# A change to a kernel

A Trainium2 kernel in raw Bass. Each change is traced through the code before it is run; then its result is given, and at the end why.

## The inputs

From the reference program:

~~~python
kernel_name = 'mk_gnn_preln_d2_gnn_r16_1deaf7'
~~~

The reference program's inputs, by name, type and shape:

~~~text
x: float32 [6250, 256]
src: int32 [100000]
dst: int32 [100000]
L0_gnn_Wp1: float32 [256, 256]
L0_gnn_bp1: float32 [256]
L0_gnn_Wm1: float32 [256, 512]
L0_gnn_bm1: float32 [256]
L0_gnn_Wm2: float32 [256, 512]
L0_gnn_bm2: float32 [256]
L0_gnn_Wm3: float32 [256, 512]
L0_gnn_bm3: float32 [256]
L0_gnn_ln2_g: float32 [256]
L0_gnn_ln2_b: float32 [256]
L0_gnn_ln3_g: float32 [256]
L0_gnn_ln3_b: float32 [256]
L1_gnn_Wq: float32 [256, 256]
L1_gnn_bq: float32 [256]
L1_gnn_Wk: float32 [256, 256]
L1_gnn_bk: float32 [256]
L1_gnn_Wv: float32 [256, 256]
L1_gnn_bv: float32 [256]
L1_gnn_Wo: float32 [256, 256]
L1_gnn_bo: float32 [256]
~~~

## The kernel

This version passes the check below. Parts that the changes do not touch are left out, as marked.

~~~python
from contextlib import ExitStack
import concourse.bass as bass
from concourse import mybir
F32, BF16, I32, I16 = mybir.dt.float32, mybir.dt.bfloat16, mybir.dt.int32, mybir.dt.int16
ALU, ACT, AX = mybir.AluOpType, mybir.ActivationFunctionType, mybir.AxisListType
P = 128
D = 256
KC = D // P
HEADS = 8
HD = D // HEADS
EPS = 1e-5
NEG = -1e30
FAR = 1_000_000.0
ACC = D + HEADS
KV = 2 * D
STATE = ACC + HEADS
SLOT = 4
# ... lines 18 to 23 stand in the diff
LEVELS = COLS + P.bit_length() - 1
NODES = 8192
class Count:
    def __init__(self, sem, start=0):
        self.sem, self.base = sem, start
    def of(self, i, u, per=UN):
        return self.base + (i * per + (u + 1))
    def close(self, n):
        self.base += n
class Chain:
    def __init__(self, eng, sem):
        self.eng, self.sem, self.base = eng, sem, 0
    def inc(self, ins):
        ins.then_inc(self.sem, 1)
        self.base += 1
        return self.base
    def link(self, ins):
        self.eng.wait_ge(self.sem, self.inc(ins))
def staged(eng, steps, un, stages):
    stages = [(delay, stage, rest[0] if rest else steps) for delay, stage, *rest in stages]
    turns = -(-max(delay + count for delay, _, count in stages) // un)
    def turn(i, active):
        for u in range(un):
            started = []
            for delay, stage, count in stages:
# ... lines 49 to 51 left out
                parts = stage(i + d, uu)
# ... lines 53 to 58 left out
def gnn_kernel(nc, x, src, dst, wp1, bp1, wm1, bm1, wm2, bm2, wm3, bm3, g2, b2, g3, b3,
               wq, bq, wk, bk, wv, bv, wo, bo, out):
    N, E = x.shape[0], src.shape[0]
# ... lines 62 to 64 left out
    NB = -(-(-(-E // P)) // J)
    NB = -(-NB // UB) * UB
    CH = NB * J
    LASTE = E - (P - 1) * CH
    EMPTY = P * CH
    PAD = NT * P - 1
    RP = -(-(-(-(E + (SLOT - 1) * N) // SLOT)) // P)
    NBA = -(-(-(-RP // R)) // UB) * UB
    RP = NBA * R
    SL = RP * SLOT
    NOROW = P * RP
    assert 0 < TAIL < P and 0 < LASTE < CH and PAD >= N
    tab = nc.dram_tensor("tab", [NT * P, D], F32, kind="Internal").ap()
    hist = nc.dram_tensor("hist", [EMPTY + 1, D], F32, kind="Internal").ap()
# ... lines 79 to 90 left out
        return bass.AP(tensor=v.tensor, offset=v.offset, ap=[[0, n], [1, v.shape[0]]])
    with ExitStack() as top:
# ... lines 93 to 95 left out
        def sb(stack, name, shape, dt=F32):
            names[name] = names.get(name, 0) + 1
            return stack.enter_context(nc.sbuf_tensor(f"{name}_{names[name]}", shape, dt))
        def sem(name):
            return top.enter_context(nc.semaphore(name))
        X = sb(top, "X", [P, NT, D])
        src_ix = sb(top, "src_ix", [P, CH + 2 * J], I32)
        dst_ix = sb(top, "dst_ix", [P, max(CH + 2 * J, SL + UB * R * SLOT)], I32)
        reset = sb(top, "reset", [P, CH])
        row_reset = sb(top, "row_reset", [P, RP])
        row_node = sb(top, "row_node", [P, RP + UB * R], I32)
# ... lines 107 to 116 stand in the diff
        stat = sb(top, "stat", [P, UN, 6])
        mv = sb(top, "mv", [P, UN, 2])
        sd = sb(top, "sd", [P, UN])
        rstd = sb(top, "rstd", [P, NT])
        nmr = sb(top, "nmr", [P, NT])
        rows_upto = sb(top, "rows_upto", [P, NT])
        rows_own = sb(top, "rows_own", [P, NT])
        trio = top.enter_context(nc.psum_tensor("trio", [P, 3 * 512], F32))
        wide = top.enter_context(nc.psum_tensor("wide", [P, 3 * 512], F32))
        tail = top.enter_context(nc.psum_tensor("tail", [P, 2 * 512], F32))
        bank = [t[:, n * 512:(n + 1) * 512] for t in (trio, wide) for n in range(3)] + [tail[:, n * 512:(n + 1) * 512] for n in range(2)]
        bank = bank[0:3] + [bank[6]] + bank[3:6] + [bank[7]]
# ... lines 129 to 131 left out
        s_misc = Count(sem("s_misc"))
# ... lines 133 to 144 left out
        c_eix, c_batch, c_w, c_e = (Count(sem(n)) for n in ("c_eix", "c_batch", "c_w", "c_e"))
        s_held = {"vector": sem("s_held_v"), "pool": sem("s_held_p")}
        s_pe = Count(sem("s_pe"))
        s_dve = Count(sem("s_dve"))
        chain = Chain(nc.vector, sem("chain"))
# ... lines 150 to 166 left out
        ones = sb(top, "ones", [P, P])
        keys_of = {w: nc.dram_tensor(f"keys{w}", [P * w + 2], I32, kind="Internal").ap() for w in (CH, RP)}
        with scope() as st0:
            zrow = sb(st0, "zrow", [1, D + STATE])
            pad2 = sb(st0, "pad2", [1, 2], I32)
            with block() as blk:
                @blk.gpsimd
                def _(g):
                    g.memset(ident[:, :], 0.0).then_inc(s_const, 1)
                    g.memset(ones[:, :], 1.0).then_inc(s_const, 1)
                    g.memset(src_ix[:, :], PAD).then_inc(s_const, 1)
                    g.memset(row_node[:, :], PAD).then_inc(s_const, 1)
                    g.memset(dst_ix[:, :], PAD).then_inc(s_const, 1)
# ... lines 180 to 188 left out
                def _(sp):
                    for c in counts:
                        sp.sem_inc(c.sem, UN)
                    sp.dma_start(X[:, 0:NT - 1, :], x[0:(NT - 1) * P, :].rearrange("(t p) f -> p t f", p=P)).then_inc(s_load, 16)
                    sp.wait_ge(s_const, 11)
                    full = (P - 1) * CH
                    for dest, v in ((src_ix, src), (dst_ix, dst)):
                        sp.dma_start(dest[0:P - 1, 0:CH], v[0:full].rearrange("(p j) -> p j", j=CH)).then_inc(s_load, 16)
                        sp.dma_start(dest[P - 1:P, 0:LASTE], v[full:E].rearrange("(p j) -> p j", p=1)).then_inc(s_load, 16)
                    sp.dma_start(X[0:TAIL, NT - 1, :], x[(NT - 1) * P:N, :]).then_inc(s_load, 16)
                    sp.dma_start(hist[EMPTY:EMPTY + 1, :], zrow[:, 0:D]).then_inc(s_load, 16)
                    sp.dma_start(ahist[NOROW:NOROW + 1, :], zrow[:, D:D + STATE]).then_inc(s_load, 16)
                    for w, keys in keys_of.items():
                        sp.dma_start(keys[0:1].rearrange("(a b) -> a b", a=1), pad2[:, 0:1]).then_inc(s_load, 16)
                        sp.dma_start(keys[P * w + 1:P * w + 2].rearrange("(a b) -> a b", a=1), pad2[:, 1:2]).then_inc(s_load, 16)
# ... lines 204 to 222 stand in the diff
                g.iota(self.jpi[:, :], [[1, self.chains], [self.chains, self.CH // self.chains]], base=0, channel_multiplier=0).then_inc(s_const, 1)
                g.iota(self.first_i[:, :], [[0, 1]], base=0, channel_multiplier=self.CH).then_inc(s_const, 1)
            def sync(self, sp):
                CH, keys = self.CH, keys_of[self.CH]
                sp.dma_start(keys[1:P * CH + 1].rearrange("(p j) -> p j", j=CH), self.order[:, 0:CH]).then_inc(s_misc2.sem, 16)
                sp.wait_ge(s_misc2.sem, s_misc2.base + 16)
# ... lines 229 to 237 stand in the diff
                chain.inc(v.tensor_copy(self.firstf[:, :], self.first_i[:, :]))
                v.wait_ge(s_misc2.sem, s_misc2.base + 32)
                chain.link(v.tensor_copy(nearf[:, :], self.near[:, :]))
                chain.link(v.tensor_tensor(neq[:, :], nearf[:, 0:CH + 1], nearf[:, 1:CH + 2], ALU.not_equal))
                chain.inc(v.tensor_scalar(self.reset[:, :], neq[:, 0:CH], NEG, None, ALU.mult))
                chain.link(v.tensor_scalar(jp[:, :], jp[:, :], FAR, None, ALU.add))
# ... lines 244 to 268 stand in the diff
                at = chain.inc(v.bn_stats(stat[:, u, :], of_y(i, u)))
                yield
                hold(v, "vector", chain.sem, at)
                v.bn_aggr(mv[:, u, :], stat[:, u, :]).then_inc(c_stat.sem, 1)
            def recip(i, u):
                v.wait_ge(c_sd.sem, c_sd.of(i, u))
                tile = bass.ds(i * UN + u, 1)
                at = chain.inc(v.reciprocal(rstd[:, tile], sd[:, u:u + 1]))
                yield
                v.wait_ge(chain.sem, at)
# ... lines 279 to 284 left out
        def project(weights, emit, stores, store_sp, per_out, now, later, begin=None, shuffle=None):
            loaded = s_misc2.base + 16 * len(now)
            with scope() as st, block() as blk:
                h, hT = ring(st, "h"), ring(st, "hT")
                @blk.vector
                def _(v):
# ... lines 291 to 300 left out
                    stages = [(0, stats), (2, recip), (7, finish)]
                    if shuffle:
                        def first(i, u):
                            v.wait_ge(s_misc2.sem, loaded)
                            shuffle(v)
                            v.sem_inc(s_dve.sem, 1)
# ... lines 307 to 322 left out
                def _(pe):
# ... lines 324 to 337 left out
                    if shuffle:
                        pe.wait_ge(s_dve.sem, s_dve.base + 1)
# ... lines 340 to 361 left out
        def max_pass(G, side, tiles, marks=None):
            with block() as blk:
                @blk.gpsimd
                def _(g):
                    if marks:
                        marks.pool(g)
                    side.start_pool(g)
                    def gather(i, b):
                        g.wait_ge(c_eix.sem, c_eix.of(i, b, UB))
                        g.wait_ge(s_hs[b].sem, s_hs[b].base + i * 16)
                        for k in range(J):
                            g.indirect_dma_start(G[b][:, k, :], None, tab, bass.IndirectOffsetOnAxis(ix[:, b, k:k + 1], 0)).then_inc(s_eg[b].sem, 16)
# ... lines 374 to 412 stand in the diff
                    if marks:
                        marks.sync(sp)
                    side.sync(sp)
                    def store(i, b):
                        sp.wait_ge(c_batch.sem, c_batch.of(i, b, UB))
                        sp.dma_start(hist_p[:, bass.ds((i * UB + b) * J, J), :], G[b][:, :, :]).then_inc(s_hs[b].sem, 16)
                    staged(sp, NB, UB, tiles.sync(sp) + [(0, store)])
                    for b in range(UB):
# ... lines 421 to 434 stand in the diff
                s_hs[b].close(NB // UB * 16)
            if marks:
                marks.close()
            side.close()
            tiles.close()
        class LayerInput:
            def __init__(self, st, w, bias, from_x, to_x=None):
                self.w, self.bias, self.from_x, self.to_x = w, bias, from_x, to_x
                self.h, self.hT = sb(st, "h", [P, UB, D]), sb(st, "hT", [P, D])
                self.turned, self.product = bank[7][:, 0:D], bank[7][:, D:2 * D]
# ... lines 445 to 451 left out
            def scalar(self, a):
                def relu(i, b):
                    a.wait_ge(c_T.sem, c_T.of(i - 1, b, UB))
                    a.activation(self.h[:, b, :], X[:, i * UB + b, :], ACT.Relu, bias=nmr[:, bass.ds(i * UB + b, 1)],
                                 scale=rstd[:, bass.ds(i * UB + b, 1)]).then_inc(c_h.sem, 1)
                def evac(i, b):
                    a.wait_ge(c_T.sem, c_T.of(i, b, UB))
                    a.activation(self.hT[:, :], self.turned, ACT.Copy).then_inc(c_hT.sem, 1)
                return [(0, relu, NT)] if self.from_x else [], (0, evac, NT)
            def sync(self, sp):
                def load(i, b):
                    sp.wait_ge(c_T.sem, c_T.of(i - 1, b, UB))
                    sp.dma_start(self.h[:, b, :], tab_t[bass.ds(i * UB + b, 1), :, :].rearrange("a p f -> p (a f)")).then_inc(s_tile[b].sem, 16)
# ... lines 465 to 481 left out
            def close(self):
                for c in (c_T, c_hT, c_mm, c_keep):
                    c.close(NT)
                if self.from_x:
                    c_h.close(NT)
                else:
                    for b in range(UB):
                        s_tile[b].close(len(range(b, NT, UB)) * 16)
        def is_first(i, b, k=0, first=1):
            return isinstance(i, int) and i * UB + b < first and k == 0
        def times(i, b, per, k=None):
            return i * (UB * per) + (b * per + (per if k is None else k))
        class Sort:
            def __init__(self, st):
# ... lines 496 to 499 left out
                self.perm = sb(st, "perm", [P, 2 * (LEVELS - COLS) - 1, P])
# ... lines 501 to 503 left out
                self.before = sb(st, "before", [NT, P])
# ... lines 505 to 507 left out
                for k in range(1, LEVELS + 1):
                    for j in range(k - COLS - 1, -1, -1):
                        self.plan.append(("cross", k, j, q, made, swaps))
                        q, made, swaps = 1 - q, made + 1, swaps + 1
# ... lines 512 to 514 left out
                    for s in range(min(k, COLS) - 1, -1, -1):
# ... lines 516 to 518 left out
                        if after is None:
                            q, made = 0, made + 2
# ... lines 521 to 532 left out
            def step(self, v, n, slot, second):
# ... lines 534 to 625 left out
                def stage(i, b):
                    e = self.entry(i * UB + b, second)
                    if e[0] == "cross":
                        k, j, q, made, swaps = e[1:]
                        pe.wait_ge(self.perms, self.perms_all)
                        pe.wait_ge(self.ready, made)
                        by = self.perm[:, j if j == k - COLS - 1 else LEVELS - COLS + j, :]
                        for c in range(0, W, 512):
                            m = pe.matmul(self.swapped[:, c:c + 512], by, self.full[q][:, c:c + 512], start=True, stop=True)
                        m.then_inc(self.swaps, 1)
# ... lines 636 to 638 left out
                    def stage(i, b):
                        self.step(v, i * UB + b, at, second)
# ... lines 641 to 649 left out
                self.hot = sb(st, "hot", [P, sum(sizes)], BF16)
# ... lines 651 to 675 left out
                    def stage(i, b):
                        n = i * UB + b
                        if n >= UB:
                            v.wait_ge(self.mm, n - UB + 1)
                        v.tensor_tensor(to[b][:, :, :, :].rearrange("p k l e -> p (k l) e"), self.iota[:, None, 0:width].to_broadcast([P, 2 * J, width]),
                                        key[:, n * J:(n + 1) * J, :].rearrange("p k l -> p (k l)")[:, :, None].to_broadcast([P, 2 * J, width]),
                                        ALU.is_equal).then_inc(self.oh, 1)
# ... lines 683 to 691 left out
            def tensor(self, pe, turn_tile, multiply_tile):
                def count(i, b):
                    n = i * UB + b
                    pe.wait_ge(self.oh, 2 * n + 2)
                    for k in range(J):
                        m = pe.matmul(self.sums, self.low[b][:, k, :, :], self.high[b][:, k, :, :], start=(n == 0 and k == 0),
                                      stop=(n == NB - 1 and k == J - 1), skip_group_check=True)
                    m.then_inc(self.mm, 1)
                return [(0, self.sort.swap(pe, False)), turn_tile, (0, count), multiply_tile]
            def scalar(self, a, evac):
                return [evac]
            def close(self):
                pass
        class Sorting:
            KEEP_AT = 4
            def __init__(self, sort):
                self.sort = sort
# ... lines 709 to 718 left out
            def tensor(self, pe, turn_tile, multiply_tile):
                return [(0, self.sort.swap(pe, True)), turn_tile, multiply_tile]
            def scalar(self, a, evac):
                return [evac]
            def close(self):
                pass
# ... lines 725 to 727 left out
            def __init__(self, st, sort):
                self.sort = sort
                self.window, self.ti = (sb(st, n, [P, SL], I32) for n in ("window", "ti"))
                self.a, self.b = (sb(st, n, [P, SL]) for n in ("a", "b"))
                self.c = sort.full[1][:, 0:SL]
                self.moved = sb(st, "moved", [P, W // 2 + SL])
                self.first = sb(st, "first", [P, 1])
                self.own_i, self.own, self.at = sb(st, "own_i", [P, 1], I32), sb(st, "own", [P, 1]), sb(st, "at", [P, 1], I32)
                self.value, self.iota = trio[:, 0:SL], wide[:, 0:SL]
                self.looked, self.found, self.stored, self.taken = (sem("spread_" + n) for n in ("looked", "found", "stored", "taken"))
                self.const0 = const_base[0]
                const_base[0] += 2
                self.need = 0
# ... lines 741 to 752 left out
                def stage(i, b):
                    n = i * UB + b
                    if n == self.LOOK:
                        g.wait_ge(self.sort.table, 16)
                        g.indirect_dma_start(self.first[:, :], None, before_row, bass.IndirectOffsetOnAxis(row_node[:, 0:1], 0)).then_inc(self.looked, 16)
                    if n == self.TAKE:
                        g.wait_ge(self.stored, 16)
                        g.wait_ge(self.found, 1)
                        g.indirect_dma_start(self.window[:, :], None, in_order, bass.IndirectOffsetOnAxis(self.at[:, 0:1], 0)).then_inc(self.taken, 16)
# ... lines 762 to 769 left out
                    def stage(i, b):
                        q = 2 * (i * UB + b - self.BEGIN) + at
                        if q < 0:
                            return
                        if q < 16:
                            self.aim(v, q)
                        elif q < 16 + 4 * COLS:
                            self.move(v, (q - 16) % 4, COLS - 1 - (q - 16) // 4)
                        elif q < 18 + 4 * COLS:
                            self.put(v, q - 16 - 4 * COLS)
# ... lines 780 to 838 left out
            def tensor(self, pe, turn_tile, multiply_tile):
                return [turn_tile, multiply_tile]
            def scalar(self, a, evac):
                return [evac]
            def close(self):
                pass
        def divide(v, a, by, quot, rest, ti, tf):
            chain.link(v.tensor_scalar(tf, a, 1.0 / by, None, ALU.mult))
            chain.link(v.tensor_copy(ti, tf))
            chain.link(v.tensor_copy(quot, ti))
            chain.link(v.scalar_tensor_tensor(out=rest, in0=quot, scalar=-float(by), in1=a, op0=ALU.mult, op1=ALU.add))
            for op, bound, step in ((ALU.is_lt, 0.0, -1.0), (ALU.is_ge, float(by), 1.0)):
                chain.link(v.tensor_scalar(tf, rest, bound, step, op, ALU.mult))
                chain.link(v.tensor_tensor(quot, quot, tf, ALU.add))
                chain.link(v.scalar_tensor_tensor(out=rest, in0=tf, scalar=-float(by), in1=rest, op0=ALU.mult, op1=ALU.add))
        class RowNodes:
            def __init__(self, space):
                parts, start = [], 0
                for size in (RP, RP, UN * P, UN * P, UN * RP, 2 * RP):
                    parts.append(space[:, start:start + size])
                    start += size
                self.iota, self.all1, eq, gt, ge, ti = parts
                self.eq, self.gt, self.ge = (x.rearrange("p (u e) -> p u e", u=UN) for x in (eq, gt, ge))
                self.ti = ti.bitcast(I32)
                self.made, self.mm = Count(sem("node_made"), 0), Count(sem("node_mm"), 0)
                self.total = bank[7][:, 0:RP]
                self.const0 = const_base[0]
                const_base[0] += 1
# ... lines 867 to 881 left out
            def tensor(self, pe):
                def count(i, u):
                    pe.wait_ge(self.made.sem, self.made.base + (i * (UN * 3) + (u + 1) * 3))
                    first = isinstance(i, int) and i * UN + u == 0
                    pe.matmul(self.total, self.gt[:, u, :], self.all1, start=first, stop=True, skip_group_check=True)
                    pe.matmul(self.total, self.eq[:, u, :], self.ge[:, u, :], start=False, stop=True,
                              skip_group_check=True).then_inc(self.mm.sem, 1)
                return [(1, count)]
# ... lines 890 to 892 left out
        def find_rows(degrees, sort):
            HIGH, LOW = degrees.HIGH, degrees.LOW
            with ExitStack() as st, block() as blk:
                space, parts, start = degrees.hot[:, :].bitcast(F32), [], 0
# ... lines 897 to 900 left out
                ti, tot, cum, stepped = ti.bitcast(I32), sets[0:3], sets[3:6], sets[6:10]
# ... lines 902 to 908 left out
                def _(pe):
# ... lines 910 to 913 left out
                    pe.wait_ge(s_dve.sem, s_dve.base + 2)
# ... lines 915 to 917 left out
                    m.then_inc(s_pe.sem, 1)
                    pe.wait_ge(s_dve.sem, s_dve.base + 3)
                    pe.transpose(bank[7][0:NT, 0:P], cum[2], ident[:, :]).then_inc(s_pe.sem, 1)
                @blk.vector
                def _(v):
                    chain.link(v.tensor_copy(sums, degrees.sums))
                    v.sem_inc(s_dve.sem, 1)
                    v.wait_ge(s_pe.sem, s_pe.base + 1)
# ... lines 926 to 936 left out
                    chain.link(v.tensor_copy(rows_own[:, :], ti))
                    v.sem_inc(s_dve.sem, 1)
                    v.wait_ge(s_pe.sem, s_pe.base + 2)
                    for k, (own, none, dest) in enumerate(((by_dst, EMPTY, node_ix), (rows_own[:, :], NOROW, node_ix2), (by_src, 0, None))):
                        c, t = cum[k], tot[k]
                        chain.link(v.tensor_copy(t, bank[2 * k + 1][:, 0:NT]))
                        chain.link(v.tensor_tensor_scan(c, ones[:, 0:NT], t, 0.0, ALU.mult, ALU.add))
                        chain.link(v.tensor_tensor(c, c, t, ALU.subtract))
                        chain.link(v.tensor_tensor(c, bank[2 * k][:, 0:NT], c, ALU.add))
                        if dest is None:
                            chain.link(v.tensor_tensor(c, c, by_src, ALU.subtract))
                            continue
                        if k:
# ... lines 950 to 961 stand in the diff
                        chain.link(v.tensor_copy(dest[:, :], c))
                    chain.link(v.tensor_tensor(has, rows_own[:, :], rows_upto[:, :], ALU.subtract))
                    chain.link(v.scalar_tensor_tensor(out=cum[2], in0=has, scalar=float(SLOT), in1=cum[2], op0=ALU.mult, op1=ALU.add))
                    v.sem_inc(s_dve.sem, 1)
                    divide(v, rows_upto[:, :], RP, end_row[:, :], end_col[:, :], ti, has)
                    v.wait_ge(s_pe.sem, s_pe.base + 3)
                    chain.link(v.tensor_copy(sort.before[:, :], bank[7][0:NT, 0:P]))
                    v.sem_inc(s_dve.sem, 1)
                @blk.sync
                def _(sp):
                    sp.wait_ge(s_dve.sem, s_dve.base + 4)
# ... lines 973 to 1019 stand in the diff
                if nodes:
                    nodes.pool(g)
                def gather(i, u):
                    g.wait_ge(c_ix.sem, c_ix.of(i, u))
                    g.wait_ge(c_T.sem, c_T.of(i - 1, u))
                    g.indirect_dma_start(pool[:, u, 0:width], None, table, bass.IndirectOffsetOnAxis(nix[:, u:u + 1], 0)).then_inc(s_gat[u].sem, 16)
                staged(g, NT, UN, [(0, gather)])
        def place_ix(v, rows_of):
            def stage(i, u):
                v.wait_ge(s_gat[u].sem, s_gat[u].base + i * 16)
                v.tensor_copy(nix[:, u:u + 1], rows_of[:, bass.ds(i * UN + u, 1)]).then_inc(c_ix.sem, 1)
            return stage
        def combine(G, U, w, gain, bias, to_table, beside=None):
            residual = gain is not None
            with scope() as st, block() as blk:
# ... lines 1035 to 1045 left out
                def _(v):
# ... lines 1047 to 1059 left out
                    def scale(i, u):
                        v.wait_ge(c_z.sem, c_z.of(i, u))
                        at = chain.inc(v.tensor_tensor(o[:, u, :], o[:, u, :], gain[:, :], ALU.mult))
# ... lines 1063 to 1068 left out
                    stages = [(0, place_ix(v, node_ix)), (5, join)]
# ... lines 1070 to 1138 left out
        def attention_pass(st, state, empty):
# ... lines 1140 to 1160 left out
            with block() as blk:
# ... lines 1162 to 1171 left out
                def _(v):
                    def place(b, n):
                        if n < NBA:
                            v.tensor_copy(ix[:, b, 0:R * SLOT].rearrange("p (e r) -> p r e", r=R), of_slot[:, :, n, :]).then_inc(c_eix.sem, 1)
                            v.tensor_copy(ix[:, b, R * SLOT:R * SLOT + R], of_row[:, :, n]).then_inc(c_eix.sem, 1)
# ... lines 1177 to 1230 left out
                def _(sp):
                    def store(i, b):
                        sp.wait_ge(c_batch.sem, c_batch.of(i, b, UB))
                        sp.dma_start(ahist_p[:, bass.ds((i * UB + b) * R, R), :], state[b][:, :, :]).then_inc(s_hs[b].sem, 16)
                    staged(sp, NBA, UB, [(0, store)])
                    for b in range(UB):
                        sp.wait_ge(s_hs[b].sem, s_hs[b].base + (NBA // UB) * 16)
# ... lines 1238 to 1244 left out
        def carry_attention(state):
            last = state[UB - 1]
            G8 = P // HEADS
            ALL = P * R
            with ExitStack() as st, block() as blk:
                wide_z = sb(st, "wide_z", [P, 2, R, G8, HEADS])
                mc = sb(st, "mc", [P, ALL + 1])
                ar = sb(st, "ar", [P, 2, ALL])
                part = sb(st, "part", [P, 3, ALL])
                sc = sb(st, "sc", [P, 3, ALL + 1])
                found = sb(st, "found", [P, R, STATE])
                top_m = sb(st, "top_m", [P, R, HEADS])
# ... lines 1257 to 1262 stand in the diff
                    return ap.rearrange("p (n r) -> p r n", r=R)
                @blk.tensor
                def _(pe):
                    pe.wait_ge(s_dve.sem, s_dve.base + 1)
                    for r in range(R):
# ... lines 1268 to 1275 stand in the diff
                            t = pe.transpose(carried[:, r, k * P:(k + 1) * P], chains_of(a)[:, r, :], ident[:, :])
                    t.then_inc(s_pe.sem, 1)
                @blk.scalar
                def _(a):
                    a.wait_ge(s_dve.sem, s_dve.base + 2)
                    a.activation(ar[:, :, :], ar[:, :, :], ACT.Exp).then_inc(c_e.sem, 1)
                    a.wait_ge(s_dve.sem, s_dve.base + 4)
                    a.activation(e2[:, :, :, :], e2[:, :, :, :], ACT.Exp).then_inc(c_e.sem, 1)
# ... lines 1284 to 1289 stand in the diff
                    v.sem_inc(s_dve.sem, 1)
# ... lines 1291 to 1299 stand in the diff
                    for k in range(3):
                        chain.link(v.tensor_tensor(part[:, k, :], turned[k], ar[:, 0, :], ALU.mult))
                    for k in range(3):
                        chain.link(v.tensor_tensor_scan(sc[:, k, 1:ALL + 1], ar[:, 1, :], part[:, k, :], 0.0, ALU.mult, ALU.add))
                    v.sem_inc(s_dve.sem, 1)
                    v.wait_ge(s_pe.sem, s_pe.base + 2)
                    v.wait_ge(s_misc.sem, m0 + 16 * R)
                    over = carried[:, :, 3 * P:3 * P + HEADS]
                    chain.link(v.tensor_tensor(top_m[:, :, :], over, found[:, :, ACC:STATE], ALU.max))
                    chain.inc(v.tensor_tensor(e2[:, 0, :, :], found[:, :, ACC:STATE], top_m[:, :, :], ALU.subtract))
                    chain.link(v.tensor_tensor(e2[:, 1, :, :], over, top_m[:, :, :], ALU.subtract))
                    v.sem_inc(s_dve.sem, 1)
# ... lines 1312 to 1319 left out
                    v.sem_inc(s_dve.sem, 1)
                @blk.gpsimd
                def _(g):
                    g.wait_ge(s_dve.sem, s_dve.base + 1)
                    for r in range(R):
                        g.indirect_dma_start(found[:, r, :], None, ahist, bass.IndirectOffsetOnAxis(row_fix_ix[:, r:r + 1], 0),
                                             bounds_check=NOROW - 1, oob_is_err=False).then_inc(s_misc.sem, 16)
                    g.wait_ge(s_dve.sem, s_dve.base + 5)
                    for r in range(R):
                        g.indirect_dma_start(ahist, bass.IndirectOffsetOnAxis(row_fix_ix[:, r:r + 1], 0), found[:, r, :], None,
                                             bounds_check=NOROW - 1, oob_is_err=False).then_inc(s_misc.sem, 16)
                    g.wait_ge(s_misc.sem, m0 + 32 * R)
# ... lines 1332 to 1335 left out
        def finish(w, bias):
            with ExitStack() as st, block() as blk:
# ... lines 1338 to 1341 left out
                def _(v):
                    def divide(i, u):
                        v.wait_ge(s_gat[u].sem, s_gat[u].base + (i * 16 + 16))
                        at = chain.inc(v.reciprocal(rz[:, u, :], pool[:, u, D:ACC]))
                        yield
                        v.wait_ge(chain.sem, at)
                        v.tensor_tensor(h[:, u, :].rearrange("p (d h) -> p d h", h=HEADS),
                                        pool[:, u, 0:D].rearrange("p (d h) -> p d h", h=HEADS),
                                        rz[:, u, None, :].to_broadcast([P, HD, HEADS]), ALU.mult).then_inc(c_h.sem, 1)
                    def join(i, u):
                        v.wait_ge(c_mm.sem, c_mm.of(i, u))
                        v.wait_ge(s_st[u].sem, s_st[u].base + i * 16)
                        at = chain.inc(v.tensor_tensor(o[:, u, :], ps_small(u), bias[:, :], ALU.add))
# ... lines 1355 to 1398 left out
        with scope() as l0:
# ... lines 1400 to 1406 left out
            with scope() as t:
# ... lines 1408 to 1415 left out
                def emit1(v, i, u):
                    at = chain.inc(v.tensor_tensor(o[:, u, :], ps_small(u), v_p1[:, :], ALU.add))
                    yield
                    v.wait_ge(chain.sem, at)
                    v.tensor_scalar(o[:, u, :], o[:, u, :], 0.0, None, ALU.max).then_inc(c_out.sem, 1)
                def store1(sp, i, u):
                    sp.dma_start(tab_t[bass.ds(i * UN + u, 1), :, :].rearrange("a p f -> p (a f)"), o[:, u, :]).then_inc(s_st[u].sem, 16)
                project([(lambda k: w_p1[:, k, :], ps_small)], emit1, 1, store1, 1, now, later)
            all_loaded()
            with scope() as g:
                G = [sb(g, f"G{b}", [P, J, D]) for b in range(UB)]
                end_row, end_col = sb(g, "end_row", [P, NT]), sb(g, "end_col", [P, NT])
# ... lines 1428 to 1434 stand in the diff
                combine(G, U, w_m1b, None, None, True, RowNodes(G[0][:, :, :].rearrange("p k f -> p (k f)").bitcast(BF16)))
                with scope() as c:
                    max_pass(G, Sorting(sort), LayerInput(c, w_m2a, v_m2, False))
                carry_max(G)
# ... lines 1439 to 1445 stand in the diff
        empty = sb(top, "empty", [P, SL])
        with scope() as l1:
            w_q, w_o = sb(l1, "w_q", [P, KC, D]), sb(l1, "w_o", [P, KC, D])
            w_kv = sb(l1, "w_kv", [P, KC, 2 * D])
            v_q, v_o, v_kv = sb(l1, "v_q", [P, D]), sb(l1, "v_o", [P, D]), sb(l1, "v_kv", [P, 2 * D])
            later = [(w_o[:, :, :], chunks(wo)), (v_o[:, :], rows(bo))]
            with scope() as t:
                as_given = sb(t, "as_given", [P, 2, KC, D])
# ... lines 1454 to 1470 left out
                def emit2(v, i, u):
                    at = chain.inc(v.tensor_tensor(okv[:, u, 0:2 * D], ps_wide(u), v_kv[:, :], ALU.add))
                    yield
                    v.wait_ge(chain.sem, at)
                    v.scalar_tensor_tensor(out=o[:, u, :], in0=ps_small(u), scalar=SC, in1=v_q[:, :], op0=ALU.mult, op1=ALU.add).then_inc(c_out.sem, 1)
                def store2(sp, i, u):
                    sp.dma_start(qtab_t[bass.ds(i * UN + u, 1), :, :].rearrange("a p f -> p (a f)"), o[:, u, :]).then_inc(s_st[u].sem, 16)
                    sp.dma_start(kvtab_t[bass.ds(i * UN + u, 1), :, :].rearrange("a p f -> p (a f)"), okv[:, u, :]).then_inc(s_st[u].sem, 16)
# ... lines 1479 to 1508 left out
~~~

## The check

Each version is built for the chip and then run in the instruction-level simulator with its race detector on. The run must end, and the outputs must be finite and agree with the reference within bounds. A version can fail by a data race, a semaphore race, a deadlock, NaN or inf, wrong values, a read of memory that it has not written, or a refusal by the build. The simulator fills memory that was never written with NaN and refuses most reads of bytes that still belong to an earlier tile.

## Change 1, to the kernel above

~~~diff
--- before.py
+++ after.py
@@ -18,6 +18,8 @@
 R = 3
 UN = 7
 J = 9
+C = 3
+STEPS = J // C
 UB = 3
 W = 1024
 COLS = W.bit_length() - 1
@@ -107,10 +109,10 @@
         ident = sb(top, "ident", [P, P])
         node_ix = sb(top, "node_ix", [P, NT], I32)
         node_ix2 = sb(top, "node_ix2", [P, NT], I32)
-        fix_ix = sb(top, "fix_ix", [P, 1], I32)
+        fix_ix = sb(top, "fix_ix", [P, C], I32)
         row_fix_ix = sb(top, "row_fix_ix", [P, R], I32)
-        Rrow = sb(top, "Rrow", [P, P])
-        row_Rrow = sb(top, "row_Rrow", [P, P * R])
+        flag = sb(top, "flag", [P, C])
+        row_flag = sb(top, "row_flag", [P, R])
         eps = sb(top, "eps", [P, 1])
         ix = sb(top, "ix", [P, UB, R * SLOT + R], I32)
         nix = sb(top, "nix", [P, UN], I32)
@@ -204,19 +206,17 @@
                     sp.wait_ge(s_load, 16 * 12)
             loads = 12
         class Marks:
-            def __init__(self, st, order, CH, reset, fix, passing, space, chains=1):
-                self.order, self.CH, self.reset, self.fix, self.passing, self.chains = order, CH, reset, fix, passing, chains
+            def __init__(self, st, order, CH, reset, fix, flag, space, chains):
+                self.order, self.CH, self.reset, self.fix, self.flag, self.chains = order, CH, reset, fix, flag, chains
                 parts, start = [], 0
-                for size in (CH + 2, CH + 2, CH + 1, CH, CH, P * chains):
+                for size in (CH + 2, CH + 2, CH + 1, CH, CH):
                     parts.append(space[:, start:start + size])
                     start += size
-                self.near, self.nearf, self.neq, self.jp, self.jpi, self.flagw = parts
+                self.near, self.nearf, self.neq, self.jp, self.jpi = parts
                 self.near, self.jpi = self.near.bitcast(I32), self.jpi.bitcast(I32)
                 self.first_i = sb(st, "first_i", [P, 1], I32)
                 self.firstf = sb(st, "firstf", [P, 1])
                 self.end = sb(st, "end", [P, chains])
-                self.flag = sb(st, "flag", [P, chains])
-                self.flagw = self.flagw.rearrange("p (n c) -> p n c", c=chains)
                 self.const0 = const_base[0]
                 const_base[0] += 2
             def pool(self, g):
@@ -229,9 +229,9 @@
                 sp.dma_start(self.near[:, :], bass.AP(tensor=keys.tensor, offset=keys.offset, ap=[[CH, P], [1, CH + 2]])).then_inc(s_misc2.sem, 16)
             def vector(self, v):
                 CH, jp, nearf, neq, end, flag = self.CH, self.jp, self.nearf, self.neq, self.end, self.flag
-                C = self.chains
+                chains = self.chains
                 def chained(ap):
-                    return ap.rearrange("p (c n) -> p c n", c=C)
+                    return ap.rearrange("p (c n) -> p c n", c=chains)
                 own, fresh = chained(nearf[:, 1:CH + 1]), chained(neq[:, 0:CH])[:, :, 0]
                 v.wait_ge(s_const, self.const0 + 2)
                 chain.inc(v.tensor_copy(jp[:, :], self.jpi[:, :]))
@@ -244,25 +244,14 @@
                 chain.inc(v.memset(chained(self.reset[:, 0:CH])[:, :, 0], NEG))
                 chain.link(v.scalar_tensor_tensor(out=jp[:, :], in0=neq[:, 1:CH + 1], scalar=-FAR, in1=jp[:, :],
                                                   op0=ALU.mult, op1=ALU.add))
-                chain.inc(v.tensor_tensor(flag[:, :], own[:, :, 0], own[:, :, CH // C - 1], ALU.not_equal))
+                chain.inc(v.tensor_tensor(flag[:, :], own[:, :, 0], own[:, :, CH // chains - 1], ALU.not_equal))
                 chain.link(v.tensor_reduce(end[:, :], chained(jp[:, :]), AX.X, ALU.min))
                 chain.inc(v.tensor_tensor(flag[:, :], flag[:, :], fresh, ALU.max))
                 chain.link(v.scalar_tensor_tensor(out=end[:, :], in0=fresh, scalar=FAR,
                                                   in1=end[:, :], op0=ALU.mult, op1=ALU.add))
-                chain.inc(v.tensor_tensor(self.flagw[:, :, :], ident[:, :, None].to_broadcast([P, P, C]),
-                                          flag[:, None, :].to_broadcast([P, P, C]), ALU.mult))
                 chain.link(v.tensor_scalar(end[:, :], end[:, :], self.firstf[:, 0:1], None, ALU.add))
                 chain.link(v.tensor_copy(self.fix[:, :], end[:, :]))
-                v.sem_inc(s_dve.sem, 1)
-                v.wait_ge(s_pe.sem, s_pe.base + 1)
-                chain.link(v.tensor_scalar(self.passing[:, :], bank[3][:, 0:P * C], NEG, None, ALU.mult))
-            def tensor(self, pe):
-                pe.wait_ge(s_dve.sem, s_dve.base + 1)
-                pe.matmul(bank[3][:, 0:P * self.chains], ones[:, :], self.flagw[:, :, :].rearrange("p n c -> p (n c)"),
-                          start=True, stop=True).then_inc(s_pe.sem, 1)
             def close(self):
-                s_dve.close(1)
-                s_pe.close(1)
                 s_misc2.close(32)
         def norm_stages(v, a, of_y):
             def stats(i, u):
@@ -374,39 +363,41 @@
                     staged(g, NB, UB, [(0, gather), (0, side.pool(g))])
                 @blk.vector
                 def _(v):
-                    chain.link(v.memset(G[UB - 1][:, J - 1, :], 0.0))
+                    chain.link(v.memset(G[UB - 1][:, J - C:J, :], 0.0))
+                    def place(b, n):
+                        if n < NB:
+                            v.tensor_copy(ix[:, b, 0:J].rearrange("p (j c) -> p c j", c=C),
+                                          src_ix[:, 0:CH].rearrange("p (c s) -> p c s", c=C)[:, :, n * STEPS:(n + 1) * STEPS]).then_inc(c_eix.sem, 1)
                     for m in range(2):
-                        v.tensor_copy(ix[:, m, 0:J], src_ix[:, m * J:(m + 1) * J]).then_inc(c_eix.sem, 1)
+                        place(m, m)
                     if marks:
                         marks.vector(v)
                     side.start(v)
-                    done = [0]
+                    done = [0] * J
                     def fold(k):
                         def stage(i, b):
-                            n = i * UB + b
+                            n, (j, c) = i * UB + b, divmod(k, C)
                             if k == 0:
                                 v.wait_ge(s_eg[b].sem, s_eg[b].base + (i * (16 * J) + 16 * J))
-                                if not is_first(i, b):
-                                    v.wait_ge(c_batch.sem, c_batch.of(i, b - 1, UB))
-                            before = G[b][:, k - 1, :] if k else G[(b - 1) % UB][:, J - 1, :]
-                            ins = v.scalar_tensor_tensor(out=G[b][:, k, :], in0=before, scalar=reset[:, bass.ds(n * J + k, 1)],
+                            if k == C - 1 and n:
+                                v.wait_ge(c_batch.sem, c_batch.of(i, b - 1, UB))
+                            elif j or n:
+                                v.wait_ge(chain.sem, done[k - C if j else k - C + J])
+                            before = G[b][:, k - C, :] if j else G[(b - 1) % UB][:, J - C + c, :]
+                            at = c * (CH // C) + n * STEPS + j
+                            ins = v.scalar_tensor_tensor(out=G[b][:, k, :], in0=before, scalar=reset[:, at:at + 1],
                                                          in1=G[b][:, k, :], op0=ALU.add, op1=ALU.max)
                             if k == J - 1:
                                 ins.then_inc(c_batch.sem, 1)
                             else:
-                                done[0] = chain.inc(ins)
-                        return stage
-                    def folded(k):
-                        def stage(i, b):
-                            if k < J - 1:
-                                v.wait_ge(chain.sem, done[0])
-                            if k == 0:
-                                v.tensor_copy(ix[:, (b + 2) % UB, 0:J], src_ix[:, bass.ds((i * UB + b) * J + 2 * J, J)]).then_inc(c_eix.sem, 1)
+                                done[k] = chain.inc(ins)
+                            if k == 2 * C - 1:
+                                place((b + 2) % UB, n + 2)
                         return stage
                     fillers, own = side.vector(v), {side.KEEP_AT: tiles.vector(v)}
                     stages = []
                     for k in range(J):
-                        stages += [(0, fold(k))] + fillers.get(k, []) + own.get(k, []) + [(0, folded(k))]
+                        stages += [(0, fold(k))] + fillers.get(k, []) + own.get(k, [])
                     staged(v, NB, UB, stages)
                 @blk.sync
                 def _(sp):
@@ -421,14 +412,12 @@
                         sp.wait_ge(s_hs[b].sem, s_hs[b].base + (NB // UB) * 16)
                 @blk.tensor
                 def _(pe):
-                    if marks:
-                        marks.tensor(pe)
                     staged(pe, NB, UB, side.tensor(pe, *tiles.tensor(pe)))
                 @blk.scalar
                 def _(a):
                     fill, evac = tiles.scalar(a)
                     staged(a, NB, UB, fill + side.scalar(a, evac))
-            c_eix.close(NB + 2)
+            c_eix.close(NB)
             c_batch.close(NB)
             for b in range(UB):
                 s_eg[b].close(NB // UB * 16 * J)
@@ -950,12 +939,12 @@
                             chain.inc(v.tensor_copy(rows_upto[:, :], c))
                         chain.link(v.tensor_scalar(has, own, 0.0, None, ALU.is_gt))
                         chain.link(v.tensor_scalar(c, c, -1.0, None, ALU.add))
-                        if k:
-                            quot, rest, sub, step = stepped
-                            divide(v, c, RP, quot, rest, ti, sub)
-                            divide(v, rest, NBA, quot, step, ti, sub)
-                            chain.link(v.scalar_tensor_tensor(out=c, in0=step, scalar=R - 1.0, in1=c, op0=ALU.mult, op1=ALU.add))
-                            chain.link(v.scalar_tensor_tensor(out=c, in0=quot, scalar=1.0 - NBA, in1=c, op0=ALU.mult, op1=ALU.add))
+                        quot, rest, sub, step = stepped
+                        wide_by, chains = ((CH, C), (RP, R))[k]
+                        divide(v, c, wide_by, quot, rest, ti, sub)
+                        divide(v, rest, wide_by // chains, quot, step, ti, sub)
+                        chain.link(v.scalar_tensor_tensor(out=c, in0=step, scalar=chains - 1.0, in1=c, op0=ALU.mult, op1=ALU.add))
+                        chain.link(v.scalar_tensor_tensor(out=c, in0=quot, scalar=1.0 - wide_by // chains, in1=c, op0=ALU.mult, op1=ALU.add))
                         chain.link(v.tensor_scalar(c, c, -float(none), None, ALU.add))
                         chain.link(v.tensor_tensor(c, c, has, ALU.mult))
                         chain.link(v.tensor_scalar(c, c, float(none), float(none), ALU.add, ALU.min))
@@ -973,47 +962,63 @@
                     sp.dma_start(before_row.rearrange("(t p) o -> t (p o)", p=P), sort.before[:, :]).then_inc(sort.table, 16)
             s_dve.close(4)
             s_pe.close(3)
+        def pass_flags(v, flags, made, chains):
+            return v.tensor_tensor(made.rearrange("p (n c) -> p n c", c=chains), ident[:, :, None].to_broadcast([P, P, chains]),
+                                   flags[:, None, :].to_broadcast([P, P, chains]), ALU.mult)
         def carry_max(G):
-            last = G[UB - 1][:, J - 1, :]
+            last = G[UB - 1][:, J - C:J, :]
+            ALL = P * C
             with ExitStack() as st, block() as blk:
-                scanned = sb(st, "scanned", [P, KC, P])
-                found = sb(st, "found", [P, D])
+                room = G[0][:, :, :].rearrange("p k f -> p (k f)")
+                made, blocked = room[:, 0:ALL], room[:, ALL:2 * ALL]
+                scanned = room[:, 2 * ALL:(2 + KC) * ALL].rearrange("p (k n) -> p k n", k=KC)
+                found = G[1][:, 0:C, :]
+                carried = wide.rearrange("p (c x) -> p c x", c=C)[:, :, 0:D]
                 m0 = s_misc.base
+                def chains_of(ap):
+                    return ap.rearrange("p (n c) -> p c n", c=C)
                 @blk.tensor
                 def _(pe):
                     for k in range(KC):
-                        t = pe.transpose(bank[0][:, k * P:(k + 1) * P], last[:, k * P:(k + 1) * P], ident[:, :])
-                    t.then_inc(s_pe.sem, 1)
+                        for c in range(C):
+                            pe.transpose(chains_of(bank[k][:, 0:ALL])[:, c, :], last[:, c, k * P:(k + 1) * P], ident[:, :])
+                    pe.wait_ge(s_dve.sem, s_dve.base + 1)
+                    pe.matmul(bank[7][:, 0:ALL], ones[:, :], made, start=True, stop=True).then_inc(s_pe.sem, 1)
                     pe.wait_ge(s_dve.sem, s_dve.base + 2)
-                    for k in range(KC):
-                        t = pe.transpose(bank[1][:, k * P:(k + 1) * P], scanned[:, k, :], ident[:, :])
+                    for c in range(C):
+                        for k in range(KC):
+                            t = pe.transpose(carried[:, c, k * P:(k + 1) * P], chains_of(scanned[:, k, :])[:, c, :], ident[:, :])
                     t.then_inc(s_pe.sem, 1)
                 @blk.vector
                 def _(v):
-                    chain.link(v.memset(found[:, :], 0.0))
+                    chain.inc(v.memset(found, 0.0))
+                    chain.inc(v.memset(scanned[:, :, 0:1], NEG))
+                    chain.link(pass_flags(v, flag, made, C))
                     v.sem_inc(s_dve.sem, 1)
-                    chain.link(v.memset(scanned[:, :, 0:1], NEG))
                     v.wait_ge(s_pe.sem, s_pe.base + 1)
+                    chain.link(v.tensor_scalar(blocked, bank[7][:, 0:ALL], NEG, None, ALU.mult))
                     for k in range(KC):
-                        chain.link(v.tensor_tensor_scan(scanned[:, k, 1:P], Rrow[:, 0:P - 1], bank[0][:, k * P:(k + 1) * P - 1],
-                                                        NEG, ALU.add, ALU.max))
+                        chain.inc(v.tensor_tensor_scan(scanned[:, k, 1:ALL], blocked[:, 0:ALL - 1], bank[k][:, 0:ALL - 1], NEG, ALU.add, ALU.max))
+                    v.wait_ge(chain.sem, chain.base)
                     v.sem_inc(s_dve.sem, 1)
                     v.wait_ge(s_pe.sem, s_pe.base + 2)
-                    v.wait_ge(s_misc.sem, m0 + 16)
-                    chain.link(v.tensor_tensor(found[:, :], bank[1][:, 0:D], found[:, :], ALU.max))
+                    v.wait_ge(s_misc.sem, m0 + 16 * C)
+                    chain.link(v.tensor_tensor(found, carried, found, ALU.max))
                     v.sem_inc(s_dve.sem, 1)
                 @blk.gpsimd
                 def _(g):
                     g.wait_ge(s_dve.sem, s_dve.base + 1)
-                    g.indirect_dma_start(found[:, :], None, hist, bass.IndirectOffsetOnAxis(fix_ix[:, 0:1], 0),
-                                         bounds_check=EMPTY - 1, oob_is_err=False).then_inc(s_misc.sem, 16)
+                    for c in range(C):
+                        g.indirect_dma_start(found[:, c, :], None, hist, bass.IndirectOffsetOnAxis(fix_ix[:, c:c + 1], 0),
+                                             bounds_check=EMPTY - 1, oob_is_err=False).then_inc(s_misc.sem, 16)
                     g.wait_ge(s_dve.sem, s_dve.base + 3)
-                    g.indirect_dma_start(hist, bass.IndirectOffsetOnAxis(fix_ix[:, 0:1], 0), found[:, :], None,
-                                         bounds_check=EMPTY - 1, oob_is_err=False).then_inc(s_misc.sem, 16)
-                    g.wait_ge(s_misc.sem, m0 + 32)
+                    for c in range(C):
+                        g.indirect_dma_start(hist, bass.IndirectOffsetOnAxis(fix_ix[:, c:c + 1], 0), found[:, c, :], None,
+                                             bounds_check=EMPTY - 1, oob_is_err=False).then_inc(s_misc.sem, 16)
+                    g.wait_ge(s_misc.sem, m0 + 32 * C)
             s_pe.close(2)
             s_dve.close(3)
-            s_misc.close(32)
+            s_misc.close(32 * C)
         def node_gathers(blk, pool, table, width, last, nodes=None):
             @blk.gpsimd
             def _(g):
@@ -1257,6 +1262,7 @@
                 e2 = sb(st, "e2", [P, 2, R, HEADS])
                 add = sb(st, "add", [P, R, ACC])
                 turned = [bank[k][:, 0:ALL] for k in range(4)]
+                made, blocked = sb(st, "made", [P, ALL]), sb(st, "blocked", [P, ALL])
                 carried = wide.rearrange("p (r x) -> p r x", r=R)
                 m0 = s_misc.base
                 def chains_of(ap):
@@ -1268,8 +1274,8 @@
                         ins = (last[:, r, 0:P], last[:, r, P:2 * P], wide_z[:, 0, r, :, :].rearrange("p a b -> p (a b)"),
                                wide_z[:, 1, r, :, :].rearrange("p a b -> p (a b)"))
                         for k, a in enumerate(ins):
-                            t = pe.transpose(chains_of(turned[k])[:, r, :], a, ident[:, :])
-                    t.then_inc(s_pe.sem, 1)
+                            pe.transpose(chains_of(turned[k])[:, r, :], a, ident[:, :])
+                    pe.matmul(bank[7][:, 0:ALL], ones[:, :], made[:, :], start=True, stop=True).then_inc(s_pe.sem, 1)
                     pe.wait_ge(s_dve.sem, s_dve.base + 3)
                     for r in range(R):
                         for k, a in enumerate((sc[:, 0, 0:ALL], sc[:, 1, 0:ALL], sc[:, 2, 0:ALL], mc[:, 0:ALL])):
@@ -1284,6 +1290,7 @@
                 @blk.vector
                 def _(v):
                     chain.inc(v.memset(found[:, :, :], 0.0))
+                    chain.link(pass_flags(v, row_flag, made[:, :], R))
                     for k in range(2):
                         chain.link(v.tensor_copy(wide_z[:, k, :, :, :], last[:, :, None, D + k * HEADS:ACC + k * HEADS]
                                                  .to_broadcast([P, R, G8, HEADS])))
@@ -1291,9 +1298,10 @@
                     chain.inc(v.memset(mc[:, 0:1], NEG))
                     chain.link(v.memset(sc[:, :, 0:1], 0.0))
                     v.wait_ge(s_pe.sem, s_pe.base + 1)
-                    chain.link(v.tensor_tensor_scan(mc[:, 1:ALL + 1], row_Rrow[:, :], turned[3], NEG, ALU.add, ALU.max))
+                    chain.link(v.tensor_scalar(blocked[:, :], bank[7][:, 0:ALL], NEG, None, ALU.mult))
+                    chain.link(v.tensor_tensor_scan(mc[:, 1:ALL + 1], blocked[:, :], turned[3], NEG, ALU.add, ALU.max))
                     chain.inc(v.tensor_tensor(ar[:, 0, :], turned[3], mc[:, 1:ALL + 1], ALU.subtract))
-                    chain.link(v.tensor_tensor(ar[:, 1, :], mc[:, 0:ALL], row_Rrow[:, :], ALU.add))
+                    chain.link(v.tensor_tensor(ar[:, 1, :], mc[:, 0:ALL], blocked[:, :], ALU.add))
                     chain.link(v.tensor_tensor(ar[:, 1, :], ar[:, 1, :], mc[:, 1:ALL + 1], ALU.subtract))
                     v.sem_inc(s_dve.sem, 1)
                     v.wait_ge(c_e.sem, c_e.base + 1)
@@ -1428,7 +1436,7 @@
                 sort = Sort(g)
                 with scope() as c:
                     degrees = Degrees(c, sort)
-                    marks = Marks(c, dst_ix, CH, reset, fix_ix, Rrow, degrees.hot[:, :].bitcast(F32))
+                    marks = Marks(c, dst_ix, CH, reset, fix_ix, flag, degrees.hot[:, :].bitcast(F32), C)
                     max_pass(G, degrees, LayerInput(c, w_m1a, v_m1, True), marks)
                     find_rows(degrees, sort)
                 carry_max(G)
@@ -1439,7 +1447,7 @@
                 combine(G, U, w_m2b, v_g2, v_b2, True)
                 with scope() as c:
                     spread = Spread(c, sort)
-                    row_marks = Marks(c, row_node, RP, row_reset, row_fix_ix, row_Rrow, sort.perm[:, :, :].rearrange("p m f -> p (m f)"), R)
+                    row_marks = Marks(c, row_node, RP, row_reset, row_fix_ix, row_flag, sort.perm[:, :, :].rearrange("p m f -> p (m f)"), R)
                     max_pass(G, spread, LayerInput(c, w_m3a, v_m3, False, v_b3), row_marks)
                 carry_max(G)
                 combine(G, U, w_m3b, v_g3, None, False)
~~~

### Trace

1. Hunks in diff order.
 - Constants: `C = 3`, `STEPS = J // C` = 3.
 - Top tensors: `fix_ix` becomes [P, 3]; `Rrow` and `row_Rrow` go; `flag` [P, 3] and `row_flag` [P, R] come.
 - `Marks`: takes `flag` and `chains`; its PE part, `flagw`, the `bank[3]` read and one count each of `s_dve` and `s_pe` go.
 - `max_pass`: `place` fills `ix` in chain order; `fold` runs three chains with `done[k]`; `folded` goes; `c_eix` closes at NB.
 - `find_rows`: the two divisions now run for k = 0 as well.
 - `carry_max`: rewritten over 384 chains, with scratch in `G[0]`, `found` in `G[1]`, banks 0, 1, 4-6, 7 and `s_misc` 32*C.
 - `carry_attention`: `made`/`blocked` and a matmul to bank 7.
 - Two call sites.

2. Marks. Is a wait lost with the removed block? The last line is now `chain.link(v.tensor_copy(self.fix...))`. `link` waits for the whole chain count, so `reset`, `flag` and `fix` are complete before the first fold. `s_dve` and `s_pe` each lose one increment, one wait and one `close`, so the bases stay consistent. `flag` is written by `not_equal`, then max with `fresh` after an intervening link. It lives in `top`, so it survives scope `c`. CH = 9*NB divides by 3, so `chained` is legal.

3. Index layout. `place(b, n)` puts chain c, step 3n+j at `ix` position 3j+c. For n = 0, positions 0..8 hold edges 0, L, 2L, 1, L+1, 2L+1, 2, ..., with L = CH/3. The fold has k = 3j+c and `at = c*L + 3n + j`: k = 4 gives c = 1, j = 1, at = L+1, which is the edge gathered there. The last batch ends at 3L-1 = CH-1, in bounds. The store puts k at hist column 9n+k = 3*(3n+j)+c, which matches the iota `[[1, chains],[chains, CH // chains]]` behind `fix`.

4. `c_eix` count. `place(0,0)` and `place(1,1)` give 2; batch n adds one at k = 5 while n+2 < NB, so the total is NB. The gather of n waits for base+n+1. Batches 0 and 1 are met by the prologue, batch 2 by batch 0's place, and the last by batch NB-3. `close(NB)` agrees. The slot overwritten at batch n held batch n-1's indices, and `s_eg` for n-1 was awaited at its k = 0.

5. Fold dependencies. At n = 0, k = 0..2 read `G[2][:, 6:9]`, zeroed by a linked memset, and need no wait. k = 3, 4, 5 wait for `done[0..2]`; k = 6, 7, 8 for `done[3..5]`. At n = 1, k = 0 waits for `done[6]`, k = 1 for `done[7]`, and k = 2 for `c_batch` = base+1, the increment of the previous k = 8. `done[8]` is never needed. A middle batch repeats this.

6. Can gather n+2 overwrite `G[(b-1)%3]` while folds 0..2 of batch n still read it? Gather n+2 needs `place` at k = 5. By that point the waits on `done[0]`, `done[1]` and `done[2]` have all passed, so the three reads are finished. The copy follows them and its completion releases the gather. It is ordered.

7. Does the store see folds 6 and 7? It waits only for `c_batch`, raised by k = 8, whose own wait covers `done[5]`. Folds 6 and 7 are earlier Vector instructions. The Trainium skill calls the Vector queue strict FIFO, and says a same-engine read-after-write still needs a semaphore. Here the reader is a DMA behind the semaphore of a later instruction on that queue. The surrounding `norm_stages` line `hold(v, "vector", chain.sem, at)` reads one shared counter across interleaved instructions, which has a meaning only if Vector completions come in order. With that order, k = 8's increment follows the writes of 6 and 7. This is the riskiest access; it rests on FIFO completion rather than on an explicit wait.

8. `find_rows`. For pos = p*CH + c*L + s: the first divide gives p and rest, the second c and s. Adding 2s and c(1-L) gives p*CH + 3s + c, the hist row. For k = 1, RP//R = NBA, as before. Indices k = 0, 1 fit the tuple; k = 2 leaves by `continue`. A node without edges may have c = -1; the product with `has` = 0 clears it. `stepped`, `ti` and `sub` are rewritten at k = 1, and k = 2 begins after that. The unpacking of `sets` is partly left out.

9. `carry_max` space and writes. ALL = 384; `made` 0:384, `blocked` 384:768, `scanned` 768:1536, inside G[0]'s 2304. `last` is in G[2] and `found` in G[1], so nothing overlaps. The end of `max_pass` waits for all stores. `scanned` column 0 is memset and 1..383 come from the scan. `blocked` and `made` are fully written before being read.

10. `carry_max` order. Vector: `found`, `scanned` and `made` are linked, then `s_dve` 1. PE's transposes need only `last`; its matmul waits for 1, then raises `s_pe` 1. The skill states that matmuls complete in program order, so banks 0 and 1 are full too. The scans finish under `v.wait_ge(chain.sem, chain.base)`, then `s_dve` 2; PE writes banks 4-6 and `s_pe` 2. GpSimd gathers after 1, scatters after 3; totals 16*C and 32*C match. Vector's max has one PSUM input. No bank is used by two engines at once.

11. `carry_max` values. ones^T times `made` gives flag[n, c] at column 3n+c, the same order as the strided transposes. scanned[t+1] = max(scanned[t] + blocked[t], last[t]), so column m holds the carry entering chain m. Chain 3n+c follows the sorted order in `dst_ix`. Rows without an end keep a FAR index and are skipped on both DMAs.

12. `carry_attention`. `made` is linked before `s_dve` 1; the matmul goes to bank 7, apart from banks 0-3 and 4-6. Its increment covers the transposes before it. `blocked` is linked before the scan and replaces `row_Rrow` at equal width. Space: 3072 bytes added in this scope against about 2 KiB freed at the top, small growth.

13. Weighing. Index maps, counts and scratch agree at the first, middle and last trips. What remains is step 7, closed by the queue's order behind `ins.then_inc(c_batch.sem, 1)`. The forecast is a pass, with a race on that store as the main alternative.

Verdict before the run: it passes the check (chance of passing: 83 in 100).

### Result

The version passed the check. It also gave the right result on a Trainium2 chip.

## Why change 1 passed

A near version failed with a data race:

~~~text
RaceCondition: Single-core race (core 0)
WRITE(G2_1) without proper synchronization with prior op READ(G2_1) which is DVE instruction #323, but this WRITE is only synchronized with DVE instructions through #322. The current op is SDMA packets on SWDGE queue 0 (qPoolDynamic) engines 0,1,2,3,4,5,6,7,8,9,10,11,12,13,14,15 (#25 on engine 0).
[cut]
~~~

From that version to this one:

~~~diff
--- before.py
+++ after.py
@@ -392,5 +392,5 @@
                             else:
                                 done[k] = chain.inc(ins)
-                            if k == 0:
+                            if k == 2 * C - 1:
                                 place((b + 2) % UB, n + 2)
                         return stage
~~~

The riskiest edge is releasing `G[(b-1)%3]` to gather n+2. In batch n, folds k = 0, 1, 2 still read columns J-C to J-1 (6, 7, 8) of that slot through `G[(b - 1) % UB][:, J - C + c, :]`. The gather's `c_eix` wait is met by the copy in `place((b + 2) % UB, n + 2)`.

In this version that copy is issued at `if k == 2 * C - 1:`, k = 5. By then folds 3, 4, 5 have waited for `done[0]`, `done[1]`, `done[2]`, so all three readers have completed. This comes from the code.

The near version placed at `k == 0`, before folds 1 and 2 were issued. Its copy could release the gather while they still had to read the slot. The message shows this: a qPoolDynamic WRITE to `G2_1` is ordered only through DVE #322, while READ #323 is unprotected. Likely #322 is the copy of batch 0, #323 a following fold, k = 1, and the write is gather 2 into `G[2]`; the message does not name them. The message supplies the rule that the write must be ordered after that read.

Folds 6 and 7 reach the store through fold 8's increment. The Trainium skill (PSUM) calls the Vector queue strict FIFO, and the result is consistent with that. The version passed the simulator and gave the right result on the chip.

The trace in hindsight. The forecast was right. Step 6 decided it: it asked whether gather n+2 could overwrite the slot under folds 0..2 and closed it with the waits at k = 3, 4, 5 before the copy, the edge the near version lacked. Step 7 named the store as the riskiest access and supported it by reading order into `hold`, whose body is left out; that part was a guess, and the near version's run points to step 6's edge instead. The passing result settles the doubt over the store for this version. Step 8 rested partly on the left-out unpacking of `sets`.

To carry over. When a fold is split into several interleaved chains that carry over from the previous buffer, check that the signal letting a DMA refill that buffer comes after, and covers, every chain's carry-in read, not just the first chain's.
